# A change to a kernel

A Trainium2 kernel in raw Bass. Each change is traced through the code before it is run; then its result is given, and at the end why.

## The inputs

From the reference program:

~~~python
kernel_name = 'mk_decoder_preln_d1_seqx_r8_e332f2'
~~~

The reference program's inputs, by name, type and shape:

~~~text
x: float32 [64, 128, 128]
ctx_768: float32 [64, 77, 96]
L0_attn_attention_mask: int32 [8, 512]
L0_attn_Wq: float32 [128, 128]
L0_attn_bq: float32 [128]
L0_attn_Wk: float32 [128, 128]
L0_attn_bk: float32 [128]
L0_attn_Wv: float32 [128, 128]
L0_attn_bv: float32 [128]
L0_attn_Wd: float32 [128, 128]
L0_attn_bd: float32 [128]
L0_attn_gamma: float32 [128]
L0_attn_beta: float32 [128]
L0_xattn_Wq: float32 [128, 128]
L0_xattn_bq: float32 [128]
L0_xattn_Wk: float32 [96, 128]
L0_xattn_bk: float32 [128]
L0_xattn_Wv: float32 [96, 128]
L0_xattn_bv: float32 [128]
L0_xattn_Wo: float32 [128, 128]
L0_xattn_bo: float32 [128]
L0_ffn_router_w: float32 [8, 128]
L0_ffn_w1: float32 [8, 128, 512]
L0_ffn_w2: float32 [8, 512, 128]
~~~

## The kernel

This version passes the check below. Parts that the changes do not touch are left out, as marked.

~~~python
from contextlib import ExitStack
import concourse.bass as bass
from concourse import mybir
F32 = mybir.dt.float32
I32 = mybir.dt.int32
U32 = mybir.dt.uint32
ALU = mybir.AluOpType
ACT = mybir.ActivationFunctionType
AX = mybir.AxisListType
ds = bass.ds
P = 128
NB = 64
T = 4
NG = NB // T
NH, HD = 16, 8
HG = 4
NK, CK = 77, 96
E, F = 8, 512
FC = F // P
CAP = max(1, int(1.25 * NB * P / E * 2))
REG = CAP + P
NREG = 2 * E
EMPTY = NREG * REG
NTILE = NB + E
ROW = P + 3
BIG = float(1 << 20)
CLAMP = 10000.0
SCALE = HD ** -0.5
EPS = 1e-5
EPS_ATTN, EPS_ATTN_LN = 1e-6, 1e-12
V_BQ, V_BK, V_BV, V_BD, V_GAMMA, V_BETA, V_BQ2, V_BK2, V_BV2, V_BO2 = range(10)
NV = 10
W_Q, W_K, W_V, W_D, W_Q2, W_O2 = range(6)
USES = [("xnT", "L"), ("aoT", "R"), ("xn2T", "M"), ("q", "L"), ("kp0", "L"), ("kp1", "L"), ("x2", "R"),
        ("kv0", "L"), ("kv1", "L"), ("pv0", "X"), ("nd0", "L"), ("pvT0", "X"), ("nd1", "L"),
        ("cT", "L"), ("pv1", "X"), ("hs", "L"), ("pvT1", "X"), ("xn3T", "R"), ("pv2", "X"),
        ("k2T", "M"), ("pvT2", "X"), ("logits", "R"), ("q2T", "M"), ("pv3", "X"), ("v2", "M"),
        ("pvT3", "X"), ("rank", "R"), ("count", "R")]
LAG = {"N": -1, "L": 0, "M": 1, "X": 2, "R": 3}
def runs(stage, i):
    return not isinstance(i, int) or 0 <= i - LAG[stage] < NG
def use_of(name, i):
    at = [n for n, _ in USES].index(name)
    bank = at % 2
    mine = [s for n, s in USES[bank::2]]
    if isinstance(i, int):
        before = sum(min(max(i - LAG[s], 0), NG) for s in mine)
    else:
        before = i * len(mine) - sum(LAG[s] for s in mine)
    return bank, before + sum(1 for n, s in USES[bank:at:2] if runs(s, i))
def decoder_layer(nc, x, ctxT, wA, wC, wr, w1, w2, vrow, vcol, out, expert_rows, y_rows):
    with ExitStack() as ctx:
        def sb(name, shape, dt=F32):
            return ctx.enter_context(nc.sbuf_tensor(name, shape, dt))
        def sem(name):
            return ctx.enter_context(nc.semaphore(name))
# ... lines 57 to 64 left out
        ones = sb("ones", [P, P])
        before = sb("before", [P, P])
# ... lines 67 to 82 left out
        mv = sb("mv", [P, T, 2])
        rs = sb("rs", [P, T])
# ... lines 85 to 105 left out
        x1 = sb("x1", [P, T, P])
        st2 = sb("st2", [P, T, 6])
        mv2 = sb("mv2", [P, T, 2])
        rs2 = sb("rs2", [P, T])
        xn2 = sb("xn2", [P, T, P])
# ... lines 111 to 114 left out
        v2 = sb("v2", [NK, T, NH, 64])
# ... lines 116 to 124 left out
        st3 = sb("st3", [P, T, 6])
        mv3 = sb("mv3", [P, T, 2])
        rs3 = sb("rs3", [P, T])
        row = sb("row", [P, T, ROW])
# ... lines 129 to 136 left out
        eg = sb("eg", [P, T])
        eg1 = sb("eg1", [P, T])
        carry = sb("carry", [P, T + 1, 2 * E])
        tot = sb("tot", [P, T, 2 * E])
        pos = sb("pos", [P, T, 2 * E])
        pick = sb("pick", [P, 2, T * 2, E])
        sel = sb("sel", [P, 2, T * 2])
# ... lines 144 to 167 left out
        bank = [ctx.enter_context(nc.psum_tensor(f"bank{m}", [P, 512], F32)) for m in range(2)]
        S = ctx.enter_context(nc.psum_tensor("S", [P, HG, 512], F32))
        PT = [ctx.enter_context(nc.psum_tensor(f"PT{m}", [P, 512], F32)) for m in range(2)]
        weights_in, ffn_in, x_in, ctx_in = sem("weights_in"), sem("ffn_in"), sem("x_in"), sem("ctx_in")
        consts, zeroed, hmask_ready = sem("consts"), sem("zeroed"), sem("hmask_ready")
        vcopied, bo_filled, bo_ready = sem("vcopied"), sem("bo_filled"), sem("bo_ready")
        cleared = sem("cleared")
        filled = [sem(f"filled{m}") for m in range(2)]
        freed = [sem(f"freed{m}") for m in range(2)]
        stats, moments, rs_part, rs_ready = sem("stats"), sem("moments"), sem("rs_part"), sem("rs_ready")
# ... lines 178 to 184 left out
        stats2, moments2, rs2_part, rs2_ready = sem("stats2"), sem("moments2"), sem("rs2_part"), sem("rs2_ready")
        xn2_ready = sem("xn2_ready")
        kblk_ready, scored = sem("kblk_ready"), sem("scored")
        m_raw, m_clipped, z_ready, z_clipped, p_ready = (sem("m_raw"), sem("m_clipped"), sem("z_ready"),
                                                         sem("z_clipped"), sem("p_ready"))
        pt_filled, pt_freed, rd_ready = sem("pt_filled"), sem("pt_freed"), sem("rd_ready")
        stats3, moments3, rs3_part, rs3_ready = sem("stats3"), sem("moments3"), sem("rs3_part"), sem("rs3_ready")
        xn3_ready, chosen, placed, eg_ready, sent = (sem("xn3_ready"), sem("chosen"), sem("placed"),
                                                     sem("eg_ready"), sem("sent"))
        table_steps, tails_known, tails_in = sem("table_steps"), sem("tails_known"), sem("tails_in")
        tab_ready, tabT_filled, tables_ready = sem("tab_ready"), sem("tabT_filled"), sem("tables_ready")
        xt_in, xt_used, meta_ready, xtT_ready, h_filled, hid_ready, hT_filled, hT_ready, y_filled, ys_ready, \
            y_sent = ([sem(f"{name}{m}") for m in range(4)] for name in (
# ... lines 198 to 201 left out
        CLEARS = 2 * NB * P // (P * 8) + 1
        block = ctx.enter_context(nc.Block())
        CHOOSE, PLACE = 12, 16
        def bc(ap, axis, n):
            ap = ap.unsqueeze(axis)
            shape = list(ap.shape)
            shape[axis] = n
            return ap.broadcast_to(shape)
        def group(t, g):
            return t[:, ds(g * T, T), :] if not isinstance(g, int) else t[:, g * T:(g + 1) * T, :]
        def wait_apart(eng, sem, count):
            if not isinstance(count, int):
                count = eng.to_reg(count)
            eng.wait_ge(consts, 5)
            eng.wait_ge(sem, count)
        def iterations(eng, body):
            for i in range(LAG["R"] + 1):
                body(i)
            with eng.Fori(LAG["R"] + 1, NG - 1) as i:
                body(i)
            for i in range(NG - 1, NG + LAG["R"]):
                body(i)
        def write_tails(sp):
            sp.wait_ge(tails_known, 1)
            sp.wait_ge(sent, NG * T * 2 * 16)
            for r in range(NREG):
                at = sp.value_load(tail_i[0:1, r:r + 1], min_val=0, max_val=EMPTY - P)
                sp.dma_start(expert_rows[ds(at, P), :], tail[:]).then_inc(tails_in, 16)
        def ffn(eng, body, last):
            for k in range(2):
                for step in range(8):
                    body(k, step // 4, step % 4)
                with eng.Fori(2, NTILE // 4) as r:
                    for u in range(4):
                        body(k, r, u)
                for u in range(last):
                    body(k, NTILE // 4, u)
        def tile_at(k, r, u, lag):
            if isinstance(r, int) and not 0 <= 4 * r + u - lag < NTILE:
                return None
            return (u - lag) % 4, k * (NTILE // 4) + r + (u - lag) // 4, r * 4 + (u - lag)
# ... lines 243 to 246 left out
            def body(k, r, u):
                t = tile_at(k, r, u, 0)
                if t is None:
                    return
                slot, used, j = t
                if not (isinstance(used, int) and used == 0):
                    sp.wait_ge(xt_used[slot], used)
                    sp.wait_ge(meta_ready[slot], used)
                col = j if isinstance(j, int) else None
                src = tab_i[k:k + 1, j:j + 1] if col is not None else tab_i[k:k + 1, ds(j, 1)]
                at = sp.value_load(src, min_val=0, max_val=EMPTY)
                sp.dma_start(xt[:, slot, :], expert_rows[ds(at, P), :]).then_inc(xt_in[slot], 16)
# ... lines 259 to 286 left out
        def ffn_scalar(act):
            def body(k, r, u):
                t = tile_at(k, r, u, 2)
                if t is not None:
                    slot, used, _ = t
                    act.wait_ge(hT_filled[slot], used + 1)
                    act.activation(hT[:, slot % 2, :], S[:, 2 + slot % 2, :], ACT.Gelu).then_inc(hT_ready[slot], 1)
            ffn(act, body, 2)
        def ffn_scatter(pool):
            def body(k, r, u):
                t = tile_at(k, r, u, 3)
                if t is not None:
                    slot, used, _ = t
                    wait_apart(pool, ys_ready[slot], used + 1)
                    pool.indirect_dma_start(
                        out=y_rows[k], out_offset=bass.IndirectOffsetOnAxis(ap=yt[:, slot, :], axis=0),
                        in_=ys[:, slot, :], in_offset=None,
                        bounds_check=NB * P - 1, oob_is_err=False).then_inc(y_sent[slot], 16)
            ffn(pool, body, 3)
# ... lines 306 to 355 left out
        def tile_before(slot, used, back):
            at, n = (slot - back) % 4, used + (slot - back) // 4
            return None if isinstance(n, int) and n < 0 else (at, n)
        def make_tables(dve):
            done = [0]
            def step(ins):
                ins.then_inc(table_steps, 1)
                done[0] += 1
                dve.wait_ge(table_steps, done[0])
# ... lines 365 to 387 left out
        def load_y(sp):
            for slot in range(4):
                sp.wait_ge(y_sent[slot], 2 * (NTILE // 4) * 16)
            def body(r, u):
                if not (isinstance(r, int) and r == 0):
                    sp.wait_ge(y_added[u], r)
                g = r * 2 + u
                for k in range(2):
                    src = (y_rows[k][g * T * P:(g + 1) * T * P] if isinstance(g, int)
                           else y_rows[k][ds(g * (T * P), T * P)])
                    sp.dma_start(yb[:, u, k], src.rearrange("(b s) h -> s b h", s=P)).then_inc(y_in[u], 16)
            halves(sp, body)
        def halves(eng, body):
            for u in range(2):
                body(0, u)
            with eng.Fori(1, NG // 2) as r:
                for u in range(2):
                    body(r, u)
        def combine(dve):
            def body(r, u):
                dve.wait_ge(y_in[u], (r + 1) * 32)
                if not (isinstance(r, int) and r == 0):
                    dve.wait_ge(out_stored[u], r * 16)
                dve.tensor_tensor(ob[:, u], yb[:, u, 0], yb[:, u, 1], ALU.add).then_inc(y_added[u], 1)
                dve.wait_ge(y_added[u], r + 1)
                dve.tensor_tensor(ob[:, u], ob[:, u], group(xs, r * 2 + u), ALU.add).then_inc(out_ready[u], 1)
            halves(dve, body)
        def store_out(act):
            def body(r, u):
                g = r * 2 + u
                act.wait_ge(out_ready[u], r + 1)
                dst = out[g * T:(g + 1) * T] if isinstance(g, int) else out[ds(g * T, T)]
                act.dma_start(dst.rearrange("b s h -> s b h"), ob[:, u]).then_inc(out_stored[u], 16)
            halves(act, body)
            for u in range(2):
                act.wait_ge(out_stored[u], NG // 2 * 16)
        @block.tensor
        def _(pe):
            pe.wait_ge(vcopied, 2)
            pe.matmul(PT[0][:, 0:P], bv2c[:], wA_s[:, W_O2], start=True, stop=True).then_inc(bo_filled, 1)
            pe.wait_ge(consts, 5)
            pe.wait_ge(bo_ready, 1)
            def begin(name, i):
                m, u = use_of(name, i)
                if not (isinstance(u, int) and u == 0):
                    pe.wait_ge(freed[m], u)
                return bank[m], filled[m]
            def scores(g, b):
                n = g * T + b
                pe.wait_ge(kblk_ready, n + 1)
                for q in range(HG):
                    if not (isinstance(n, int) and n == 0):
                        pe.wait_ge(z_ready, n * 4 - 3 + q)
                    ins = pe.matmul(S[:, q, 0:HG * NK], q2[32 * q:32 * q + 32, b * P:(b + 1) * P],
                                    kblk[32 * q:32 * q + 32, b].rearrange("p h k -> p (h k)"),
                                    start=True, stop=True)
                    if q % 2:
                        ins.then_inc(scored, 1)
            def weights_by_values(g, b, i):
                n = g * T + b
                pe.wait_ge(p_ready, n + 1)
                def transposes(c):
                    if not (isinstance(n, int) and n == 0 and c < 2):
                        pe.wait_ge(pt_freed, n * 4 + c - 1)
                    for h in range(HG):
                        at = (c * HG + h) * NK
                        ins = pe.transpose(PT[c % 2][0:NK, h * P:(h + 1) * P], z[:, b % 2, at:at + NK], ident[:])
                    ins.then_inc(pt_filled, 1)
                transposes(0)
                transposes(1)
                pv, done = begin(f"pv{b}", i)
                for q in range(HG):
                    pe.wait_ge(pt_freed, n * 4 + q + 1)
                    at = slice(64 * (q % 2), 64 * (q % 2) + 64)
                    for j in range(HG):
                        h = q * HG + j
                        ins = pe.matmul(pv[at, (q // 2) * P:(q // 2 + 1) * P], v2[:, b, h, :],
                                        pT[:, b % 2, h * P:(h + 1) * P], start=(j == 0), stop=(j == HG - 1))
                    if q < 2:
                        transposes(q + 2)
                ins.then_inc(done, 1)
            def output_T(g, b, i):
                m, u = use_of(f"pv{b}", i)
                pe.wait_ge(freed[m], u + 1)
                dst, done = begin(f"pvT{b}", i)
                for half in range(2):
                    ins = pe.transpose(dst[:, half * P:(half + 1) * P], pvs[:, b % 2, half * P:(half + 1) * P],
                                       ident[:])
                ins.then_inc(done, 1)
            def each_tile(name, i, lhsT, rhs, width=P, tiles=range(T)):
                dst, done = begin(name, i)
                for n, b in enumerate(tiles):
                    ins = pe.matmul(dst[:, n * width:(n + 1) * width], lhsT(b), rhs(b), start=True, stop=True)
                ins.then_inc(done, 1)
            def transpose_tiles(name, i, src):
                dst, done = begin(name, i)
                for b in range(T):
                    ins = pe.transpose(dst[:, b * P:(b + 1) * P], src(b), ident[:])
                ins.then_inc(done, 1)
            def part(ap):
                return lambda b: ap[:, b * P:(b + 1) * P]
            def body(i):
                L, M, X, R = (runs(stage, i) for stage in "LMXR")
                gm, gx, gr = (i - LAG[stage] for stage in "MXR")
                if L:
                    pe.wait_ge(xn_ready, i * T + T)
                    transpose_tiles("xnT", i, lambda b: xn[:, b, :])
                if X:
                    scores(gx, 0)
                if R:
                    transpose_tiles("aoT", i, lambda b: ao[:, b, :])
                if M:
                    pe.wait_ge(xn2_ready, gm * T + T)
                    transpose_tiles("xn2T", i, lambda b: xn2[:, b, :])
                if L:
                    m, u = use_of("xnT", i)
                    pe.wait_ge(freed[m], u + 1)
                    dst, done = begin("q", i)
                    pe.matmul(dst[:], wA_s[:, W_Q], xnT[:], start=True, stop=True).then_inc(done, 1)
                    for half in range(2):
                        each_tile(f"kp{half}", i, part(xnT),
# ... lines 509 to 512 left out
                    pe.wait_ge(freed[m], u + 1)
                    each_tile("x2", i, part(aoT), lambda b: wA_s[:, W_O2])
                if X:
                    scores(gx, 1)
                if L:
                    m, u = use_of("kp1", i)
                    pe.wait_ge(freed[m], u + 1)
                    pe.wait_ge(kk_ready, i + 1)
                    for half in range(2):
                        each_tile(f"kv{half}", i, lambda b: kk[:, b, :], lambda b: kvb[:, b, P:2 * P + 1],
                                  width=P + 1, tiles=range(2 * half, 2 * half + 2))
                if X:
                    weights_by_values(gx, 0, i)
                if L:
                    pe.wait_ge(qT_ready, i + 1)
                    numerators(i, 0)
                if X:
                    output_T(gx, 0, i)
                if L:
                    numerators(i, 1)
                if X:
                    scores(gx, 2)
                if L:
                    m, u = use_of("nd1", i)
                    pe.wait_ge(freed[m], u + 1)
# ... lines 538 to 543 left out
                    each_tile("hs", i, part(cT), lambda b: wA_s[:, W_D])
                if X:
                    output_T(gx, 1, i)
                    scores(gx, 3)
                if R:
                    pe.wait_ge(xn3_ready, gr * T + T)
                    transpose_tiles("xn3T", i, lambda b: row[:, b, 0:P])
                if X:
                    weights_by_values(gx, 2, i)
                if M:
                    pe.wait_ge(ctx_in, gm * 16 + 16)
                    dst, done = begin("k2T", i)
                    pe.matmul(dst[:, 0:T * NK], wC_s[:, 0], cg[:], start=True, stop=True).then_inc(done, 1)
                if X:
                    output_T(gx, 2, i)
# ... lines 559 to 561 left out
                    each_tile("logits", i, part(xn3T), lambda b: wr_s[:], width=E)
                if M:
                    m, u = use_of("xn2T", i)
                    pe.wait_ge(freed[m], u + 1)
                    dst, done = begin("q2T", i)
                    pe.matmul(dst[:], wA_s[:, W_Q2], xn2T[:], start=True, stop=True).then_inc(done, 1)
                if X:
                    weights_by_values(gx, 3, i)
# ... lines 570 to 576 left out
                    output_T(gx, 3, i)
                if R:
                    pe.wait_ge(chosen, (gr + 1) * CHOOSE)
                    flat = hot[:].rearrange("p b k e -> p (b k e)")
                    dst, done = begin("rank", i)
                    pe.matmul(dst[:, 0:T * 2 * E], before[:], flat, start=True, stop=True).then_inc(done, 1)
                    dst, done = begin("count", i)
                    pe.matmul(dst[:, 0:T * 2 * E], ones[:], flat, start=True, stop=True).then_inc(done, 1)
            def numerators(i, half):
                m, u = use_of(f"kv{half}", i)
                pe.wait_ge(freed[m], u + 1)
                each_tile(f"nd{half}", i, part(qT), lambda b: kvm[:, b, :], width=P + NH,
                          tiles=range(2 * half, 2 * half + 2))
            iterations(pe, body)
            pe.wait_ge(tab_ready, 1)
            pe.transpose(bank[0][0:4, 0:P], tab[:, 4:8], ident[:]).then_inc(tabT_filled, 1)
            ffn_tensor(pe)
        @block.sync
        def _(sp):
# ... lines 596 to 600 left out
            def load_x(g):
                if not (isinstance(g, int) and g == 0):
                    sp.wait_ge(x_in, g * 16)
                src = x[ds(g * T, T)] if not isinstance(g, int) else x[g * T:(g + 1) * T]
                sp.dma_start(group(xs, g), src.rearrange("b s h -> s b h")).then_inc(x_in, 16)
            def load_ctx(g):
                c = T * NK
                if not (isinstance(g, int) and g == 0):
                    b, n = use_of("v2", g - 1 + LAG["M"])
                    sp.wait_ge(filled[b], n + 1)
                src = ctxT[:, ds(g * c, c)] if not isinstance(g, int) else ctxT[:, g * c:(g + 1) * c]
                sp.dma_start(cg[:], src).then_inc(ctx_in, 16)
# ... lines 613 to 629 left out
        def _(act):
# ... lines 631 to 641 left out
            def empty(dst, name, i, cols=512, rows=P, **kw):
                b, n = use_of(name, i)
                act.wait_ge(filled[b], n + 1)
                if kw:
                    act.activation(dst, bank[b][0:rows, 0:cols], ACT.Identity, **kw).then_inc(freed[b], 1)
                else:
                    act.copy(dst, bank[b][0:rows, 0:cols]).then_inc(freed[b], 1)
            def exponentials(g, b):
                n = g * T + b
                act.wait_ge(z_clipped, n + 1)
                act.activation(z[:, b % 2, :], z[:, b % 2, :], ACT.Exp).then_inc(p_ready, 1)
            def weights_T(g, b, i):
                n = g * T + b
                for c in range(4):
                    act.wait_ge(pt_filled, n * 4 + c + 1)
                    act.copy(pT[:, b % 2, c * 512:(c + 1) * 512], PT[c % 2][0:NK, :]).then_inc(pt_freed, 1)
                empty(pvs[:, b % 2, :], f"pv{b}", i, cols=2 * P)
            def body(i):
                L, M, X, R = (runs(stage, i) for stage in "LMXR")
# ... lines 661 to 715 left out
        def _(pool):
# ... lines 717 to 747 left out
            pool.tensor_copy(j_f[:], j_i[:]).then_inc(consts, 1)
            def inverse_root(dst, variance, eps, moments, part, ready, g):
                wait_apart(pool, moments, g * T + T)
                pool.tensor_scalar(dst[:], variance, eps, None, ALU.add).then_inc(part, 1)
                pool.wait_ge(part, g + 1)
                pool.tensor_tensor(dst[:], dst[:], expo[:], ALU.pow).then_inc(ready, 1)
            pool.wait_ge(weights_in, 80)
            pool.wait_ge(hmask_ready, 2)
            pool.wait_ge(bo_ready, 1)
            def body(i):
                N, L, M, R = (runs(stage, i) for stage in "NLMR")
                gm, gr = (i - LAG[stage] for stage in "MR")
                if L:
                    pool.wait_ge(xn_ready, i * T + T)
                    pool.tensor_tensor(xb[:], xn[:], bc(vb[:, V_BD], 1, T), ALU.add).then_inc(xb_ready, 1)
                    pool.tensor_tensor(xbeta[:], group(xs, i), bc(vb[:, V_BETA], 1, T), ALU.add)\
                        .then_inc(xbeta_ready, 1)
                if R:
                    inverse_root(rs3, mv3[:, :, 1], EPS, moments3, rs3_part, rs3_ready, gr)
                if L:
                    inverse_root(hrs, hmv[:, :, 1], EPS_ATTN_LN, hmoments, hrs_part, hrs_ready, i)
                    pool.wait_ge(hn_ready, i * T + T)
                    pool.tensor_tensor(hg[:], hn[:], bc(vb[:, V_GAMMA], 1, T), ALU.mult).then_inc(hg_ready, 1)
                    inverse_root(rs2, mv2[:, :, 1], EPS, moments2, rs2_part, rs2_ready, i)
                    wait_apart(pool, x1_ready, i + 1)
                    pool.tensor_tensor(group(xs, i), x1[:], bc(bo_all[:], 1, T), ALU.add).then_inc(x1_kept, 1)
                if M:
                    m, u = use_of("k2T", i)
                    pool.wait_ge(freed[m], u + 1)
                    for b in range(T):
                        pool.tensor_tensor(kblk[:, b], bc(k2[:, b * NK:(b + 1) * NK], 1, HG),
                                           bc(hmask[:], 2, NK), ALU.mult).then_inc(kblk_ready, 1)
                if N:
                    inverse_root(rs, mv[:, :, 1], EPS, moments, rs_part, rs_ready, i + 1)
                if R:
                    wait_apart(pool, placed, (gr + 1) * PLACE)
                    for b in range(T):
                        for k in range(2):
                            pool.indirect_dma_start(
                                out=expert_rows, out_offset=bass.IndirectOffsetOnAxis(
                                    ap=slot[:, b * 2 + k:b * 2 + k + 1], axis=0),
                                in_=row[:, b, :], in_offset=None,
                                bounds_check=EMPTY - 1, oob_is_err=False).then_inc(sent, 16)
            inverse_root(rs, mv[:, :, 1], EPS, moments, rs_part, rs_ready, 0)
            iterations(pool, body)
            ffn_scatter(pool)
        @block.vector
        def _(dve):
            dve.wait_ge(consts, 5)
            dve.tensor_reduce(hmask[:], bmask[:].rearrange("p (q j d) -> p j q d", q=HG, d=HD)[:, :, :, 0],
                              AX.X, ALU.add).then_inc(hmask_ready, 1)
            dve.tensor_copy(hmask16[:], bmask[:].rearrange("p (h d) -> p h d", d=HD)[:, :, 0]).then_inc(hmask_ready, 1)
            dve.wait_ge(hmask_ready, 2)
            dve.wait_ge(bo_filled, 1)
            dve.tensor_tensor(bo_all[:], PT[0][:, 0:P], vb[:, V_BO2], ALU.add).then_inc(bo_ready, 1)
            def moments_of(src, st, mv, sem_stats, sem_moments, g):
                for b in range(T):
                    dve.bn_stats(st[:, b, :], src(b)).then_inc(sem_stats, 1)
                for b in range(T):
                    wait_apart(dve, sem_stats, g * T + b + 1)
                    dve.bn_aggr(mv[:, b, :], st[:, b, :]).then_inc(sem_moments, 1)
            def normal(dst, src, mv, rs, rs_ready, ready, g):
                dve.wait_ge(rs_ready, g + 1)
                for b in range(T):
                    dve.tensor_scalar(dst(b), src(b), mv[:, b, 0:1], rs[:, b:b + 1], ALU.subtract, ALU.mult)\
                       .then_inc(ready, 1)
            def tile_of(g):
                return lambda b: (xs[:, g * T + b, :] if isinstance(g, int)
                                  else xs[:, ds(g * T + b, 1), :].rearrange("p a h -> p (a h)"))
            def softmax_shift(g, b):
                n = g * T + b
                for half in range(2):
                    qs = slice(2 * half, 2 * half + 2)
                    dve.wait_ge(scored, n * 2 + half + 1)
                    dve.tensor_reduce(mraw[:, half, :].rearrange("p (q h) -> p q h", q=2),
                                      S[:, qs, 0:HG * NK].rearrange("p q (h k) -> p q h k", k=NK),
                                      AX.X, ALU.max).then_inc(m_raw, 1)
                    dve.wait_ge(m_raw, n * 2 + half + 1)
                    dve.tensor_scalar(mclip[:, half, :], mraw[:, half, :], CLAMP, -CLAMP, ALU.min, ALU.max)\
                       .then_inc(m_clipped, 1)
                    dve.wait_ge(m_clipped, n * 2 + half + 1)
                    if not (isinstance(n, int) and n < 2):
                        dve.wait_ge(pt_filled, n * 4 - 4)
                    for q in range(2):
                        c = (2 * half + q) * HG * NK
                        dve.scalar_tensor_tensor(
                            out=z[:, b % 2, c:c + HG * NK].rearrange("p (h k) -> p h k", k=NK),
                            in0=S[:, 2 * half + q, 0:HG * NK].rearrange("p (h k) -> p h k", k=NK),
                            scalar=-CLAMP, in1=bc(mclip[:, half, q * HG:(q + 1) * HG], 2, NK),
                            op0=ALU.max, op1=ALU.subtract).then_inc(z_ready, 1)
                dve.wait_ge(z_ready, n * 4 + 4)
                dve.tensor_scalar(z[:, b % 2, :], z[:, b % 2, :], 0.0, None, ALU.min).then_inc(z_clipped, 1)
            def softmax_divide(g, b, i):
                n = g * T + b
                m, u = use_of(f"pvT{b}", i)
                pv = bank[m][:, 0:2 * P].rearrange("p (q c) -> p q c", c=64)
                dve.wait_ge(filled[m], u + 1)
                dve.reciprocal(rd[:], pv[:, :, 32:32 + HG]).then_inc(rd_ready, 1)
                dve.wait_ge(rd_ready, n + 1)
                dve.tensor_tensor(ao[:, b, :].rearrange("p (q j d) -> p q j d", j=HG, d=HD),
                                  pv[:, :, 0:32].rearrange("p q (j d) -> p q j d", d=HD),
                                  bc(rd[:], 3, HD), ALU.mult).then_inc(freed[m], 1)
            def choose(g, i):
                done = [0]
                def step(ins):
                    ins.then_inc(chosen, 1)
                    done[0] += 1
                def settle():
                    dve.wait_ge(chosen, g * CHOOSE + done[0])
                m, u = use_of("logits", i)
                dve.wait_ge(filled[m], u + 1)
                dve.tensor_copy(lg[:], bank[m][:, 0:T * E].rearrange("p (b e) -> p b e", e=E)).then_inc(freed[m], 1)
                dve.wait_ge(freed[m], u + 1)
                src = lg
                for k in range(2):
                    step(dve.tensor_reduce(top[:, k, :], src[:], AX.X, ALU.max))
                    settle()
                    step(dve.tensor_tensor(tie[:], src[:], bc(top[:, k, :], 2, E), ALU.is_equal))
                    settle()
                    step(dve.tensor_tensor(tie[:], tie[:], bc(e_f[:, 1, 0, :], 1, T), ALU.mult))
                    settle()
                    step(dve.tensor_reduce(tiem[:], tie[:], AX.X, ALU.max))
                    settle()
                    step(dve.tensor_tensor(hot[:, :, k, :], bc(e_f[:, 1, 0, :], 1, T), bc(tiem[:], 2, E),
                                           ALU.is_equal))
                    if k == 0:
                        settle()
                        step(dve.scalar_tensor_tensor(out=low[:], in0=hot[:, :, 0, :], scalar=-3e38,
                                                      in1=lg[:], op0=ALU.mult, op1=ALU.add))
                        settle()
                        src = low
                step(dve.tensor_tensor(gap[:], top[:, 1, :], top[:, 0, :], ALU.subtract))
                assert done[0] == CHOOSE
            def place(g, i):
                done = [0]
                def step(ins):
                    ins.then_inc(placed, 1)
                    done[0] += 1
                def settle():
                    dve.wait_ge(placed, g * PLACE + done[0])
                for name, into in (("rank", pos), ("count", tot)):
                    m, u = use_of(name, i)
                    dve.wait_ge(filled[m], u + 1)
                    dve.tensor_copy(into[:], bank[m][:, 0:T * 2 * E].rearrange("p (b e) -> p b e", b=T))\
                       .then_inc(freed[m], 1)
                dve.wait_ge(eg_ready, g + 1)
                step(dve.tensor_scalar(eg1[:], eg[:], 1.0, None, ALU.add))
                settle()
                step(dve.reciprocal(row[:, :, P + 1], eg1[:]))
                settle()
                step(dve.tensor_tensor(row[:, :, P + 2], eg[:], row[:, :, P + 1], ALU.mult))
                toks = tok_i[:, g * T:(g + 1) * T] if isinstance(g, int) else tok_i[:, ds(g * T, T)]
                step(dve.tensor_copy(row[:, :, P].bitcast(I32), toks))
                dve.wait_ge(freed[m], u + 1)
                for b in range(T):
                    if b:
                        settle()
                    step(dve.tensor_tensor(carry[:, b + 1, :], carry[:, b, :], tot[:, b, :], ALU.add))
                m, u = use_of("rank", i)
                dve.wait_ge(freed[m], u + 1)
                settle()
                step(dve.tensor_tensor(pos[:], pos[:], carry[:, 0:T, :], ALU.add))
                settle()
                step(dve.tensor_copy(carry[:, 0, :], carry[:, T, :]))
                hot8 = hot[:].rearrange("p b k e -> p (b k) e")
                step(dve.tensor_tensor(pick[:, 0], hot8, pos[:].rearrange("p b (k e) -> p (b k) e", k=2), ALU.mult))
                step(dve.tensor_tensor(pick[:, 1].rearrange("p (b k) e -> p b (k e)", k=2),
                                       hot[:].rearrange("p b k e -> p b (k e)"),
                                       bc(e_f[:, 0].rearrange("p k e -> p (k e)"), 1, T), ALU.mult))
                settle()
                step(dve.tensor_reduce(sel[:], pick[:], AX.X, ALU.add))
                settle()
                step(dve.tensor_scalar(over[:], sel[:, 0], float(CAP), BIG, ALU.is_gt, ALU.mult))
                step(dve.tensor_tensor(slot_f[:], sel[:, 0], sel[:, 1], ALU.add))
                settle()
                step(dve.tensor_tensor(slot[:], slot_f[:], over[:], ALU.add))
                assert done[0] == PLACE
            def body(i):
                N, L, X, R = (runs(stage, i) for stage in "NLXR")
# ... lines 927 to 929 left out
                if L:
# ... lines 931 to 935 left out
                    for half in range(2):
                        m, u = use_of(f"kp{half}", i)
                        dve.wait_ge(filled[m], u + 1)
                        dve.tensor_tensor(kvb[:, 2 * half:2 * half + 2, 0:2 * P],
                                          bank[m][:].rearrange("p (b h) -> p b h", b=2),
                                          bc(vb[:, V_BK:V_BV + 1].rearrange("p a h -> p (a h)"), 1, 2),
                                          ALU.add).then_inc(freed[m], 1)
                if R:
                    m, u = use_of("x2", i)
                    dve.wait_ge(filled[m], u + 1)
                    dve.wait_ge(x1_kept, gr + 1)
                    dve.tensor_tensor(group(xs, gr), bank[m][:].rearrange("p (b h) -> p b h", b=T),
                                      group(xs, gr), ALU.add).then_inc(freed[m], 1)
                    wait_apart(dve, freed[m], u + 1)
                    moments_of(tile_of(gr), st3, mv3, stats3, moments3, gr)
                if L:
                    dve.wait_ge(ek_ready, i + 1)
                    dve.wait_ge(rk_ready, i + 1)
                    dve.scalar_tensor_tensor(out=kk[:], in0=ek[:], scalar=1.0, in1=rk[:], op0=ALU.min, op1=ALU.add)\
                       .then_inc(kk_ready, 1)
                if X:
                    softmax_shift(gx, 1)
                if R:
                    if not (isinstance(gr, int) and gr == 0):
                        dve.wait_ge(sent, gr * (T * 2 * 16))
                    normal(lambda b: row[:, b, 0:P], tile_of(gr), mv3, rs3, rs3_ready, xn3_ready, gr)
                if L:
                    for half in range(2):
                        m, u = use_of(f"kv{half}", i)
                        pair = slice(2 * half, 2 * half + 2)
                        got = bank[m][:, 0:2 * (P + 1)].rearrange("p (b h) -> p b h", b=2)
                        dve.wait_ge(filled[m], u + 1)
                        dve.tensor_tensor(kvm[:, pair, 0:P], got[:, :, 0:P], bc(bmask[:], 1, 2), ALU.mult)\
                           .then_inc(kvm_ready, 1)
                        dve.scalar_tensor_tensor(out=kvm[:, pair, P:P + NH],
                                                 in0=got[:, :, P:P + 1].broadcast_to([P, 2, NH]), scalar=EPS_ATTN,
                                                 in1=bc(hmask16[:], 1, 2), op0=ALU.add, op1=ALU.mult)\
                           .then_inc(freed[m], 1)
                    attention_divide(i, 0)
                if X:
                    softmax_divide(gx, 0, i)
                if L:
                    attention_divide(i, 1)
                if X:
                    softmax_shift(gx, 2)
                if L:
                    m, u = use_of("hs", i)
                    dve.wait_ge(filled[m], u + 1)
                    dve.wait_ge(xb_ready, i + 1)
                    dve.tensor_tensor(hs[:], bank[m][:].rearrange("p (b h) -> p b h", b=T), xb[:], ALU.add)\
# ... lines 986 to 994 left out
                if L:
                    dve.wait_ge(hg_ready, i + 1)
                    dve.wait_ge(xbeta_ready, i + 1)
                    dve.tensor_tensor(x1[:], hg[:], xbeta[:], ALU.add).then_inc(x1_ready, 1)
                    wait_apart(dve, x1_ready, i + 1)
                    moments_of(lambda b: x1[:, b, :], st2, mv2, stats2, moments2, i)
                    normal(lambda b: xn2[:, b, :], lambda b: x1[:, b, :], mv2, rs2, rs2_ready, xn2_ready, i)
                if X:
                    softmax_divide(gx, 2, i)
                if R:
                    choose(gr, i)
                if N:
                    wait_apart(dve, x_in, (i + 1) * 16 + 16)
                    moments_of(tile_of(i + 1), st, mv, stats, moments, i + 1)
                if X:
                    softmax_divide(gx, 3, i)
                if N:
                    normal(lambda b: xn[:, b, :], tile_of(i + 1), mv, rs, rs_ready, xn_ready, i + 1)
                if R:
                    place(gr, i)
            def attention_divide(i, half):
                m, u = use_of(f"nd{half}", i)
                pair = slice(2 * half, 2 * half + 2)
                got = bank[m][:, 0:2 * (P + NH)].rearrange("p (b h) -> p b h", b=2)
                dve.wait_ge(filled[m], u + 1)
                dve.reciprocal(rdn[:, pair, :], got[:, :, P:P + NH]).then_inc(rdn_ready, 1)
                dve.wait_ge(rdn_ready, i * 2 + half + 1)
                dve.tensor_tensor(cx[:, pair, :].rearrange("p b (h d) -> p b h d", d=HD),
                                  got[:, :, 0:P].rearrange("p b (h d) -> p b h d", d=HD),
                                  bc(rdn[:, pair, :], 3, HD), ALU.mult).then_inc(freed[m], 1)
            dve.wait_ge(x_in, 16)
            moments_of(tile_of(0), st, mv, stats, moments, 0)
            normal(lambda b: xn[:, b, :], tile_of(0), mv, rs, rs_ready, xn_ready, 0)
# ... lines 1028 to 1031 left out
def kernel(**inputs):
# ... lines 1033 to 1036 left out
    A, C, M = "L0_attn_", "L0_xattn_", "L0_ffn_"
# ... lines 1038 to 1052 left out
    args = [nc.dram_tensor(k, v.shape, F32, kind="ExternalInput").ap() for k, v in arrays.items()]
    out = nc.dram_tensor("out", [NB, P, P], F32, kind="ExternalOutput").ap()
    expert_rows = nc.dram_tensor("expert_rows", [EMPTY + P, ROW], F32, kind="Internal").ap()
    y_rows = [nc.dram_tensor(f"y_rows{k}", [NB * P, P], F32, kind="Internal").ap() for k in range(2)]
# ... lines 1057 to 1060 left out
~~~

## The check

Each version is built for the chip and then run in the instruction-level simulator with its race detector on. The run must end, and the outputs must be finite and agree with the reference within bounds. A version can fail by a data race, a semaphore race, a deadlock, NaN or inf, wrong values, a read of memory that it has not written, or a refusal by the build. The simulator fills memory that was never written with NaN and refuses most reads of bytes that still belong to an earlier tile.

## Change 1, to the kernel above

~~~diff
--- before.py
+++ after.py
@@ -32,10 +32,9 @@
 NV = 10
 W_Q, W_K, W_V, W_D, W_Q2, W_O2 = range(6)
 USES = [("xnT", "L"), ("aoT", "R"), ("xn2T", "M"), ("q", "L"), ("kp0", "L"), ("kp1", "L"), ("x2", "R"),
-        ("kv0", "L"), ("kv1", "L"), ("pv0", "X"), ("nd0", "L"), ("pvT0", "X"), ("nd1", "L"),
+        ("pv0", "X"), ("kv0", "L"), ("kv1", "L"), ("pvT0", "X"), ("nd0", "L"), ("nd1", "L"),
         ("cT", "L"), ("pv1", "X"), ("hs", "L"), ("pvT1", "X"), ("xn3T", "R"), ("pv2", "X"),
-        ("k2T", "M"), ("pvT2", "X"), ("logits", "R"), ("q2T", "M"), ("pv3", "X"), ("v2", "M"),
-        ("pvT3", "X"), ("rank", "R"), ("count", "R")]
+        ("k2T", "M"), ("pvT2", "X"), ("logits", "R"), ("q2T", "M"), ("pv3", "X"), ("v2", "M"), ("pvT3", "X")]
 LAG = {"N": -1, "L": 0, "M": 1, "X": 2, "R": 3}
 def runs(stage, i):
     return not isinstance(i, int) or 0 <= i - LAG[stage] < NG
@@ -137,7 +136,6 @@
         eg = sb("eg", [P, T])
         eg1 = sb("eg1", [P, T])
         carry = sb("carry", [P, T + 1, 2 * E])
-        tot = sb("tot", [P, T, 2 * E])
         pos = sb("pos", [P, T, 2 * E])
         pick = sb("pick", [P, 2, T * 2, E])
         sel = sb("sel", [P, 2, T * 2])
@@ -168,6 +166,8 @@
         bank = [ctx.enter_context(nc.psum_tensor(f"bank{m}", [P, 512], F32)) for m in range(2)]
         S = ctx.enter_context(nc.psum_tensor("S", [P, HG, 512], F32))
         PT = [ctx.enter_context(nc.psum_tensor(f"PT{m}", [P, 512], F32)) for m in range(2)]
+        ranks = S[:, 0, HG * NK:HG * NK + T * 2 * E]
+        counts = S[:, 1, HG * NK:HG * NK + T * 2 * E]
         weights_in, ffn_in, x_in, ctx_in = sem("weights_in"), sem("ffn_in"), sem("x_in"), sem("ctx_in")
         consts, zeroed, hmask_ready = sem("consts"), sem("zeroed"), sem("hmask_ready")
         vcopied, bo_filled, bo_ready = sem("vcopied"), sem("bo_filled"), sem("bo_ready")
@@ -191,6 +191,7 @@
         stats3, moments3, rs3_part, rs3_ready = sem("stats3"), sem("moments3"), sem("rs3_part"), sem("rs3_ready")
         xn3_ready, chosen, placed, eg_ready, sent = (sem("xn3_ready"), sem("chosen"), sem("placed"),
                                                      sem("eg_ready"), sem("sent"))
+        ranked = sem("ranked")
         table_steps, tails_known, tails_in = sem("table_steps"), sem("tails_known"), sem("tails_in")
         tab_ready, tabT_filled, tables_ready = sem("tab_ready"), sem("tabT_filled"), sem("tables_ready")
         xt_in, xt_used, meta_ready, xtT_ready, h_filled, hid_ready, hT_filled, hT_ready, y_filled, ys_ready, \
@@ -514,6 +515,8 @@
                     each_tile("x2", i, part(aoT), lambda b: wA_s[:, W_O2])
                 if X:
                     scores(gx, 1)
+                if X:
+                    weights_by_values(gx, 0, i)
                 if L:
                     m, u = use_of("kp1", i)
                     pe.wait_ge(freed[m], u + 1)
@@ -522,13 +525,10 @@
                         each_tile(f"kv{half}", i, lambda b: kk[:, b, :], lambda b: kvb[:, b, P:2 * P + 1],
                                   width=P + 1, tiles=range(2 * half, 2 * half + 2))
                 if X:
-                    weights_by_values(gx, 0, i)
+                    output_T(gx, 0, i)
                 if L:
                     pe.wait_ge(qT_ready, i + 1)
                     numerators(i, 0)
-                if X:
-                    output_T(gx, 0, i)
-                if L:
                     numerators(i, 1)
                 if X:
                     scores(gx, 2)
@@ -577,11 +577,11 @@
                     output_T(gx, 3, i)
                 if R:
                     pe.wait_ge(chosen, (gr + 1) * CHOOSE)
+                    if not (isinstance(gr, int) and gr == 0):
+                        pe.wait_ge(placed, gr * PLACE)
                     flat = hot[:].rearrange("p b k e -> p (b k e)")
-                    dst, done = begin("rank", i)
-                    pe.matmul(dst[:, 0:T * 2 * E], before[:], flat, start=True, stop=True).then_inc(done, 1)
-                    dst, done = begin("count", i)
-                    pe.matmul(dst[:, 0:T * 2 * E], ones[:], flat, start=True, stop=True).then_inc(done, 1)
+                    pe.matmul(ranks, before[:], flat, start=True, stop=True)
+                    pe.matmul(counts, ones[:], flat, start=True, stop=True).then_inc(ranked, 1)
             def numerators(i, half):
                 m, u = use_of(f"kv{half}", i)
                 pe.wait_ge(freed[m], u + 1)
@@ -769,6 +769,9 @@
                     pool.wait_ge(hn_ready, i * T + T)
                     pool.tensor_tensor(hg[:], hn[:], bc(vb[:, V_GAMMA], 1, T), ALU.mult).then_inc(hg_ready, 1)
                     inverse_root(rs2, mv2[:, :, 1], EPS, moments2, rs2_part, rs2_ready, i)
+                if N:
+                    inverse_root(rs, mv[:, :, 1], EPS, moments, rs_part, rs_ready, i + 1)
+                if L:
                     wait_apart(pool, x1_ready, i + 1)
                     pool.tensor_tensor(group(xs, i), x1[:], bc(bo_all[:], 1, T), ALU.add).then_inc(x1_kept, 1)
                 if M:
@@ -777,8 +780,6 @@
                     for b in range(T):
                         pool.tensor_tensor(kblk[:, b], bc(k2[:, b * NK:(b + 1) * NK], 1, HG),
                                            bc(hmask[:], 2, NK), ALU.mult).then_inc(kblk_ready, 1)
-                if N:
-                    inverse_root(rs, mv[:, :, 1], EPS, moments, rs_part, rs_ready, i + 1)
                 if R:
                     wait_apart(pool, placed, (gr + 1) * PLACE)
                     for b in range(T):
@@ -878,18 +879,13 @@
                         src = low
                 step(dve.tensor_tensor(gap[:], top[:, 1, :], top[:, 0, :], ALU.subtract))
                 assert done[0] == CHOOSE
-            def place(g, i):
+            def place(g):
                 done = [0]
                 def step(ins):
                     ins.then_inc(placed, 1)
                     done[0] += 1
                 def settle():
                     dve.wait_ge(placed, g * PLACE + done[0])
-                for name, into in (("rank", pos), ("count", tot)):
-                    m, u = use_of(name, i)
-                    dve.wait_ge(filled[m], u + 1)
-                    dve.tensor_copy(into[:], bank[m][:, 0:T * 2 * E].rearrange("p (b e) -> p b e", b=T))\
-                       .then_inc(freed[m], 1)
                 dve.wait_ge(eg_ready, g + 1)
                 step(dve.tensor_scalar(eg1[:], eg[:], 1.0, None, ALU.add))
                 settle()
@@ -898,15 +894,14 @@
                 step(dve.tensor_tensor(row[:, :, P + 2], eg[:], row[:, :, P + 1], ALU.mult))
                 toks = tok_i[:, g * T:(g + 1) * T] if isinstance(g, int) else tok_i[:, ds(g * T, T)]
                 step(dve.tensor_copy(row[:, :, P].bitcast(I32), toks))
-                dve.wait_ge(freed[m], u + 1)
+                dve.wait_ge(ranked, g + 1)
                 for b in range(T):
                     if b:
                         settle()
-                    step(dve.tensor_tensor(carry[:, b + 1, :], carry[:, b, :], tot[:, b, :], ALU.add))
-                m, u = use_of("rank", i)
-                dve.wait_ge(freed[m], u + 1)
+                    step(dve.tensor_tensor(carry[:, b + 1, :], carry[:, b, :], counts[:, b * 2 * E:(b + 1) * 2 * E],
+                                           ALU.add))
                 settle()
-                step(dve.tensor_tensor(pos[:], pos[:], carry[:, 0:T, :], ALU.add))
+                step(dve.tensor_tensor(pos[:], ranks.rearrange("p (b e) -> p b e", b=T), carry[:, 0:T, :], ALU.add))
                 settle()
                 step(dve.tensor_copy(carry[:, 0, :], carry[:, T, :]))
                 hot8 = hot[:].rearrange("p b k e -> p (b k) e")
@@ -946,8 +941,6 @@
                     dve.wait_ge(x1_kept, gr + 1)
                     dve.tensor_tensor(group(xs, gr), bank[m][:].rearrange("p (b h) -> p b h", b=T),
                                       group(xs, gr), ALU.add).then_inc(freed[m], 1)
-                    wait_apart(dve, freed[m], u + 1)
-                    moments_of(tile_of(gr), st3, mv3, stats3, moments3, gr)
                 if L:
                     dve.wait_ge(ek_ready, i + 1)
                     dve.wait_ge(rk_ready, i + 1)
@@ -956,9 +949,9 @@
                 if X:
                     softmax_shift(gx, 1)
                 if R:
-                    if not (isinstance(gr, int) and gr == 0):
-                        dve.wait_ge(sent, gr * (T * 2 * 16))
-                    normal(lambda b: row[:, b, 0:P], tile_of(gr), mv3, rs3, rs3_ready, xn3_ready, gr)
+                    m, u = use_of("x2", i)
+                    wait_apart(dve, freed[m], u + 1)
+                    moments_of(tile_of(gr), st3, mv3, stats3, moments3, gr)
                 if L:
                     for half in range(2):
                         m, u = use_of(f"kv{half}", i)
@@ -971,11 +964,15 @@
                                                  in0=got[:, :, P:P + 1].broadcast_to([P, 2, NH]), scalar=EPS_ATTN,
                                                  in1=bc(hmask16[:], 1, 2), op0=ALU.add, op1=ALU.mult)\
                            .then_inc(freed[m], 1)
+                if X:
+                    softmax_divide(gx, 0, i)
+                if L:
                     attention_divide(i, 0)
-                if X:
-                    softmax_divide(gx, 0, i)
-                if L:
                     attention_divide(i, 1)
+                if R:
+                    if not (isinstance(gr, int) and gr == 0):
+                        dve.wait_ge(sent, gr * (T * 2 * 16))
+                    normal(lambda b: row[:, b, 0:P], tile_of(gr), mv3, rs3, rs3_ready, xn3_ready, gr)
                 if X:
                     softmax_shift(gx, 2)
                 if L:
@@ -998,20 +995,21 @@
                     dve.tensor_tensor(x1[:], hg[:], xbeta[:], ALU.add).then_inc(x1_ready, 1)
                     wait_apart(dve, x1_ready, i + 1)
                     moments_of(lambda b: x1[:, b, :], st2, mv2, stats2, moments2, i)
-                    normal(lambda b: xn2[:, b, :], lambda b: x1[:, b, :], mv2, rs2, rs2_ready, xn2_ready, i)
-                if X:
-                    softmax_divide(gx, 2, i)
-                if R:
-                    choose(gr, i)
                 if N:
                     wait_apart(dve, x_in, (i + 1) * 16 + 16)
                     moments_of(tile_of(i + 1), st, mv, stats, moments, i + 1)
                 if X:
-                    softmax_divide(gx, 3, i)
+                    softmax_divide(gx, 2, i)
+                if R:
+                    choose(gr, i)
+                if L:
+                    normal(lambda b: xn2[:, b, :], lambda b: x1[:, b, :], mv2, rs2, rs2_ready, xn2_ready, i)
                 if N:
                     normal(lambda b: xn[:, b, :], tile_of(i + 1), mv, rs, rs_ready, xn_ready, i + 1)
-                if R:
-                    place(gr, i)
+                if X:
+                    softmax_divide(gx, 3, i)
+                if R:
+                    place(gr)
             def attention_divide(i, half):
                 m, u = use_of(f"nd{half}", i)
                 pair = slice(2 * half, 2 * half + 2)
~~~

### Trace

1. Hunks in order.
- `USES`: `pv0` before `kv0`, `pvT0` before `nd0`; `rank`, `count` dropped; 26 entries.
- `tot` removed.
- `ranks`, `counts`: PSUM columns 308:372 of `S[:, 0]`, `S[:, 1]`.
- New semaphore `ranked`.
- PE: `weights_by_values(gx, 0)` before `kv`, `output_T(gx, 0)` before both `numerators`.
- PE: rank and count matmuls write `S`, wait on `placed`, increment `ranked`.
- Pool: N `inverse_root` moves ahead of `x1_kept` and `kblk`.
- DVE `place`: copies removed, reads `counts` and `ranks` after `ranked`.
- DVE: `moments3`, the `row` normal, `softmax_divide(gx, 0)`, N moments, the `xn2` normal and `softmax_divide(gx, 3)` move.

2. Banks. `bank = at % 2`. New indices: pv0 7, kv0 8, kv1 9, pvT0 10, nd0 11, nd1 12, cT 13, up to pvT3 25. Bank 0: xnT, xn2T, kp0, x2, kv0, pvT0, nd1, pv1, pvT1, pv2, pvT2, q2T, v2. Bank 1: aoT, q, kp1, pv0, kv1, nd0, cT, hs, xn3T, k2T, logits, pv3, pvT3. Each has 13 uses. The PE order is now x2, pv0, kv0, kv1, pvT0, nd0, nd1, which follows `USES`. For i = 3, bank 1 `before` = five L × 3 + one M × 2 + three X × 1 + four R × 0 = 20; the loop formula gives 13·3 − (0 + 1 + 6 + 12) = 20. The counts agree.

3. Can a bank be freed out of order? `begin` waits `freed[m] >= u`, so each bank has one use open at a time. DVE frees x2 (b0), kv0 (b0), kv1 (b1), pvT0 (b0), nd0 (b1), nd1 (b0): the order of its new code. ACT frees pv0 (b1) in `weights_T`, between kp1 and kv1. The moved `wait_apart(dve, freed[m], u + 1)` for x2 is met by DVE's own increment; kv0, the next use of bank 0, is freed later by DVE itself. That wait names one increment.

4. ACT's order. The ACT `body` (lines 661 to 715) is left out. The bank-1 order q, kp1, pv0 is as before for ACT's uses. New waits on PE: `weights_by_values(gx, 0)` now precedes `kv`. It needs `p_ready` and `pt_freed` from ACT; `kv0`, `kv1` are emptied by DVE, and `kk_ready` comes from DVE before `softmax_shift(gx, 1)`. No printed ACT helper waits on a `kv` use, so no cycle shows.

5. DVE against PE in the first half of trip i = 5. `softmax_shift(gx, 1)` needs `scored` from `scores(gx, 1)`, issued before `weights_by_values`, and `pt_filled >= n*4 - 4` with n = 13: 48, reached by tile 11 in trip 4. The `kvm` step waits for kv0, which follows `weights_by_values(gx, 0)`; its `begin("pv0")` needs kp1 freed, done earlier on DVE. `output_T(gx, 0)` needs kv0 freed, then `softmax_divide` frees pvT0 for nd1. The chain advances.

6. Pool against DVE. Pool order: rs3, hrs, hg, rs2, rs, `x1_kept`, `kblk`, scatter. DVE order: moments3, `row` normal (needs rs3), hs moments, x1, moments2, N moments, `softmax_divide(gx, 2)`, `choose`, both normals. N `inverse_root` waits `moments >= (i+1)*T + T`, given before `softmax_divide(gx, 2)`. Pool then reaches `kblk` after k2T is freed; PE's k2T does not depend on pool's later steps. `rs` is rewritten only after new moments, which DVE issues after the previous normal. `xn` is overwritten by the N normal after `x1_ready`, behind `xb_ready`. No cycle and no new overlap.

7. `row` and `rs3`. The `sent` wait moved with the normal, and still precedes it and `place`'s writes into `row`. PE's `xn3T` waits `xn3_ready` after `scores(gx, 3)`, later than the moved normal needs. Closed by the `sent` line.

8. New operands. `HG * NK` = 308 and `T * 2 * E` = 64, so columns 308:372 lie inside one 512-column bank and apart from scores in 0:308. Each `tensor_tensor` in `place` has one PSUM input. Both regions are written by matmuls before `dve.wait_ge(ranked, g + 1)`; the Trainium skill, TensorE page, states matmuls complete in program order, so the increment on the counts matmul covers ranks. `start=True` clears written-bits only, and every matmul into `S` is a single start/stop group, so data stand. The `placed` count stays 16: 4 + 4 carry + 8.

9. Rank matmul against earlier readers of `S` banks 0 and 1. `placed >= gr * PLACE` covers the previous `place`. `softmax_shift(gx, 3)` finished before `p_ready`, which `weights_by_values(gx, 3)` waited for. Ordered.

10. `place` reads against later PE writes of the same banks. Trip i = 3, gr = 0: PE issues both matmuls, increments `ranked` to 1, and enters trip 4. There it waits `xn_ready >= 4*4 + 4 = 20`, which DVE's N normal gave in trip 3 before `place`. It transposes xnT into bank 0 after v2 is freed by ACT. Then `scores(gx = 2, 0)`, n = 8: `kblk_ready >= 9`, incremented by pool in trip 3 before its `placed` wait, and `z_ready >= 29 + q`, already 32 from tile 7. Nothing here waits on `placed`. The matmuls write `S[:, 0, 0:308]` and `S[:, 1, 0:308]`, all 128 partitions, while DVE, released by the same `ranked`, reads `counts` four times from bank `S[:, 1]` and then `ranks` from `S[:, 0]`.

11. Does anything else order them? Before the change the last DVE read of `S` in a trip was `softmax_shift`, guarded by `z_ready`; `place` read `bank[m]`, guarded by `freed`. The removed copies took those `freed` increments with them. The `placed` wait guards only the next rank matmul, at the end of trip 4. The columns are disjoint, but the Trainium skill, PSUM page, states that two engines on one bank and quadrant collide even at different columns, and that guarding goes by bank. So the PE write and the DVE read are unordered on one bank, in every trip from 3 through 16; in trip 17 the next trip has no X stage.

12. Tail. After trip 18 PE waits `tab_ready`, which follows DVE's table steps, before `ffn_tensor` uses `S`; `make_tables` and `ffn_tensor` are left out.

13. Weighing. Build limits and counts close on printed lines; the deadlock checks also rest on ACT's order, which is left out. The unordered pair of step 10, `scores(gx, 0)` writing banks `S[:, 0]` and `S[:, 1]` while `place` reads `ranks` and `counts`, has no semaphore between it on any schedule and is first met at the turn from trip 3 to trip 4. The remaining doubt is whether the detector tracks PSUM by bank or by bytes. The forecast is a PSUM bank conflict reported as a data race.

Verdict before the run: it fails with a data race (chance of passing: 22 in 100).

### Result

The version failed with a data race.

~~~text
PsumBankConflict: PSUM bank conflict (core 0): DVE READ(S) and the earlier PE WRITE(S) both use PSUM bank 3, partitions 0-31, and nothing orders them: the earlier instruction is PE instruction #459 and engine DVE is only synchronized with PE instructions through #453.
Prior Instruction I-776 :  PE Matmult wait:S[z_ready]>=R[PE_tmp_773] out=[dt.float32@S_set+512:[[2048, 128], [1, 308]]] in=[dt.float32@kblk_set+39424:[[1232, 32], [1, 308]], dt.float32@q2_set+16384:[[512, 32], [1, 128]]] start_tensor_calc=True stop_tensor_calc=True tile_size=(32, 128) tile_position=(32, 0)  update:S[scored]++1
Current Instruction I-6376 : DVE TensorTensor wait:S[ranked]>=1 out=[dt.float32@carry_set+16:[[80, 128], [1, 16]]] in=[dt.float32@carry_set:[[80, 128], [1, 16]], dt.float32@S_set+820:[[2048, 128], [1, 16]]] op=AluOpType.add  update:S[placed]++1
~~~

## Trying a fix

Step 10 found this: PE #459 is `scores(gx, 0)` at q = 1, writing bank 3; DVE's carry add reads `counts` there after `ranked` >= 1, synchronized only through #453. PE must wait for place's five `S` reads, which should themselves not depend on `eg_ready`.

~~~diff
--- before.py
+++ after.py
@@ -495,4 +495,6 @@
                     transpose_tiles("xnT", i, lambda b: xn[:, b, :])
                 if X:
+                    if not (isinstance(gr, int) and gr < 1):
+                        pe.wait_ge(placed, (gr - 1) * PLACE + T + 1)
                     scores(gx, 0)
                 if R:
@@ -887,4 +889,13 @@
                 def settle():
                     dve.wait_ge(placed, g * PLACE + done[0])
+                dve.wait_ge(ranked, g + 1)
+                for b in range(T):
+                    if b:
+                        settle()
+                    step(dve.tensor_tensor(carry[:, b + 1, :], carry[:, b, :], counts[:, b * 2 * E:(b + 1) * 2 * E],
+                                           ALU.add))
+                settle()
+                step(dve.tensor_tensor(pos[:], ranks.rearrange("p (b e) -> p b e", b=T), carry[:, 0:T, :], ALU.add))
+                settle()
                 dve.wait_ge(eg_ready, g + 1)
                 step(dve.tensor_scalar(eg1[:], eg[:], 1.0, None, ALU.add))
@@ -895,12 +906,4 @@
                 toks = tok_i[:, g * T:(g + 1) * T] if isinstance(g, int) else tok_i[:, ds(g * T, T)]
                 step(dve.tensor_copy(row[:, :, P].bitcast(I32), toks))
-                dve.wait_ge(ranked, g + 1)
-                for b in range(T):
-                    if b:
-                        settle()
-                    step(dve.tensor_tensor(carry[:, b + 1, :], carry[:, b, :], counts[:, b * 2 * E:(b + 1) * 2 * E],
-                                           ALU.add))
-                settle()
-                step(dve.tensor_tensor(pos[:], ranks.rearrange("p (b e) -> p b e", b=T), carry[:, 0:T, :], ALU.add))
                 settle()
                 step(dve.tensor_copy(carry[:, 0, :], carry[:, T, :]))
~~~

Four carry adds and the `pos` add become `place` increments 1 to 5, so PE's count covers every read of `ranks` and `counts`. The new `settle()` orders increment 6 after the counted five; the total stays 16. Those reads need only `ranked` and finished DVE work, not `eg_ready`, so PE waits for nothing of its own later trip. The risk left is a fault in the unprinted ACT body that the first one hid. Chance of passing: 82 in 100.

The patched version passed the check.

The pass confirms that the wait on `placed` orders `scores(gx, 0)` after all five reads of `S`, for `ranks` and `counts` alike; the version was not run on a chip. It cures the fault and keeps the copies out. It gives up the overlap of those scores with `place`'s reads. Moving the `eg_ready` wait was a precaution about ACT's order, which is left out; no run tested it alone.

## Why change 1 failed

The Trainium skill's PSUM page gives the rule: accesses of two engines must be ordered per bank and quadrant, even at disjoint columns. The `scores` lines stand in the original kernel too. There `z_ready` covered DVE's reads of `S`, and `place` copied from `bank[m]` under `freed`.

By that page, an overlap on a chip raises a collision error and can corrupt the reads (not run).

The trace in hindsight. Steps 10 and 11 decided it.

Step 2 is false: "five L", "four R", "= 20". Bank 1 has six L, one M, three X and three R uses, so 18 + 2 + 3 + 0 = 23, and 39 − (0 + 1 + 6 + 9) = 23. The two counts still agree. Step 8's "Each `tensor_tensor` in `place` has one PSUM input" is too wide: only the four `carry` adds and the `pos` add read PSUM, one input each, and the others read none; the limit of one still holds.

The message settles step 13's doubt: between two engines the detector tracks PSUM by bank and quadrant, not bytes.

Step 4 (ACT's order), step 10 ("v2 is freed by ACT") and step 12 (`tab_ready`) rested on left-out lines. The same hazard on `ranks` in `S[:, 0]` is not reported; in the patched version the one wait covers both banks.

To carry over. When a result moves into spare columns of a PSUM bank that other matmuls also write, list every TensorE write into that bank, the next trip's included, and check that each is ordered by a semaphore against the new reader.
